# A change to a kernel

A Trainium2 kernel in raw Bass. Each change is traced through the code before it is run; then its result is given, and at the end why.

## The inputs

The reference program's inputs, by name, type and shape:

~~~text
L0_attn_x: float32 [4, 1024, 128]
L0_attn_Wq: float32 [128, 128]
L0_attn_Wk: float32 [128, 128]
L0_attn_Wv: float32 [128, 128]
L0_attn_Wo: float32 [128, 128]
L0_attn_bo: float32 [128]
L0_attn_rel_emb: float32 [17]
L0_ffn_W_in: float32 [128, 128]
L0_ffn_b_in: float32 [128]
L0_ffn_W_gate: float32 [128, 8]
L0_ffn_b_gate: float32 [8]
L0_ffn_W1: float32 [8, 128, 512]
L0_ffn_b1: float32 [8, 512]
L0_ffn_W2: float32 [8, 512, 128]
L0_ffn_b2: float32 [8, 128]
L0_ffn_W_out: float32 [128, 128]
L0_ffn_b_out: float32 [128]
~~~

## The kernel

This version passes the check below. Parts that the changes do not touch are left out, as marked.

~~~python
from contextlib import ExitStack
import concourse.bass as bass
from concourse import mybir
F32 = mybir.dt.float32
BF16 = mybir.dt.bfloat16
ALU = mybir.AluOpType
ACT = mybir.ActivationFunctionType
AXX = mybir.AxisListType.X
P = 128
BATCH = 4
SEQ = 1024
TOKENS = BATCH * SEQ
TILES = TOKENS // P
CHUNK = 512
CHUNKS = TOKENS // CHUNK
TPC = CHUNK // P
# ... lines 17 to 19 left out
HEADS = 16
HD = 8
CLIP = 16
GROUPS = HEADS // 4
QT = SEQ // P
BAND = P + CLIP
# ... lines 26 to 28 left out
SCALE = float(HD) ** -0.5
C_ID, C_SHIFT, C_NEG, C_SEL, C_QLO, C_KLO, C_ONE = 0, 128, 448, 576, 704, 705, 706
C_ALL = 707
# ... lines 32 to 44 left out
def build(nc, x, Wq, Wk, Wv, Wo, bo, rel_emb, W_in, b_in, W_gate, b_gate, W1, b1, W2, b2,
          W_out, b_out, cst, out, phases=("f1", "at", "f2")):
    ctx = ExitStack()
    with ctx:
# ... lines 49 to 52 left out
        PS = ctx.enter_context(nc.psum_tensor("PS", [P, 8, CHUNK], F32))
        bank = [PS[:, i, :] for i in range(8)]
        X = sb("X", [P, TILES, P])
        C = sb("C", [P, C_ALL])
        ident = C[:, C_ID:C_ID + P]
        ident_bf = sb("ident_bf", [P, P], BF16)
        neg_bf = sb("neg_bf", [P, P], BF16)
# ... lines 60 to 75 left out
        xn = sb("xn", [P, 2, TPC, P])
        big = sb("big", [P, 33000])
        def carve():
            at = [0]
            def take(shape, dt=F32, parts=P):
                n = 1
                for s in shape:
                    n *= s
                words = n if dt == F32 else (n + 1) // 2
                v = big[0:parts, at[0]:at[0] + words]
                at[0] += words
                assert at[0] <= 33000, at[0]
                if dt != F32:
                    v = v.bitcast(dt)
                names = " ".join(f"a{i}" for i in range(len(shape)))
                if len(shape) > 1:
                    v = v.rearrange(f"p ({names}) -> p {names}", **{f"a{i}": s for i, s in enumerate(shape)})
                return v
            return take
        take = carve()
# ... lines 96 to 100 left out
        moT = take([CHUNK])
        routeT = take([CHUNK], parts=EXPERTS)
        route_c = take([TPC, EXPERTS])
        logits, oh1, oh2, rtmp, route = (take([TILES, EXPERTS]) for _ in range(5))
        top1, top2, rt1, rt2 = (take([TILES]) for _ in range(4))
        take = carve()
        wq_hi, wq_lo, wk_hi, wk_lo = (take([GROUPS, P], BF16) for _ in range(4))
        wv_hi, wv_lo = take([P], BF16), take([P], BF16)
# ... lines 109 to 116 stand in the diff
        KM = take([2, 4, SEQ], BF16)
        T = take([QT, 4, BAND])
        TD = take([QT, 4, P])
        E = take([2, QT, 4, 32], parts=CLIP)
        mxp = take([QT, 4, 3])
        nmax, nmr = take([QT, 4]), take([QT, 4])
        M4 = take([QT, P], BF16)
# ... lines 124 to 131 stand in the diff
        wq_rep = ptw[:, 1536:2048].rearrange("p (h r) -> p h r", h=HEADS)
        wk_rep = ptw[:, 2048:2560].rearrange("p (h r) -> p h r", h=HEADS)
        s_x = sem("x_loaded")
        s_w = sem("weights_loaded")
        s_stage = sem("expert_weights_staged")
        s_hi = sem("expert_hi_ready")
        s_lo = sem("expert_lo_ready")
        s_vc = sem("vector_chain")
# ... lines 140 to 146 left out
        def link(dve, ins):
            chain[0] += 1
            ins.then_inc(s_vc, 1)
            dve.wait_ge(s_vc, chain[0])
# ... lines 151 to 156 left out
        F = {1: ffn_semaphores(1), 2: ffn_semaphores(2)}
        def dve_stats(dve, stats_sem, sd_sem):
# ... lines 159 to 170 left out
            dve.sem_inc(stats_sem, 1)
# ... lines 172 to 175 left out
            link(dve, dve.tensor_scalar(tmp1[:], tmp1[:], -0.5, 1.5, ALU.mult, ALU.add))
            link(dve, dve.tensor_tensor(rstd[:], rstd[:], tmp1[:], ALU.mult))
        def dve_normalise(dve, xn_ready, tr_full):
            with dve.Fori(0, CHUNKS // 2) as c2:
                for u in range(2):
                    dve.wait_ge(tr_full, c2 * 2 + (u + 1))
                    for k in range(TPC):
                        t = bass.ds(c2 * (2 * TPC) + (u * TPC + k), 1)
# ... lines 184 to 255 stand in the diff
                    lead = not (first and g == 0)
                    pb, pg = (b, g - 1) if g else (b - 1, GROUPS - 1)
                    for ev in slot_plan(g, lead):
                        handler(eng, ev, b, g, pb, pg, first and g == 0, first and g <= 1)
            batch(0, True)
            with eng.Fori(1, BATCH) as b:
                batch(b, False)
            for ev in TAIL:
                handler(eng, ev, BATCH, 0, BATCH - 1, GROUPS - 1, False, False)
        def attention_handlers():
            a = {s_: sem("attn_" + s_) for s_ in (
                "stats", "sd", "xn_ready", "tr_full", "xT_ready", "hi_ready", "lo_ready", "w_loaded", "w_rep", "w_hi",
# ... lines 268 to 274 stand in the diff
                return pb * (GROUPS * per) + (pg * per + k)
            def pe_h(pe, ev, b, g, pb, pg, fresh, young):
                kind = ev[0]
                par, ppar = g % 2, pg % 2
                if kind == "A":
                    ag, p = ev[1], ev[2]
                    w_h, w_l = (wq_hi, wq_lo) if p < 2 else (wk_hi, wk_lo)
                    cols = bass.ds(b * SEQ + CHUNK * (p % 2), CHUNK)
                    misc_wait(pe)
                    pe.matmul(bank[7], w_h[:, ag, :], t_hi[:, cols], start=True, stop=False)
                    pe.matmul(bank[7], w_h[:, ag, :], t_lo[:, cols], start=False, stop=False)
                    pe.matmul(bank[7], w_l[:, ag, :], t_hi[:, cols], start=False, stop=True).then_inc(a["pr_full"], 1)
                    misc_used(a["pr_ready"], at_group(b, ag, 4, p + 1))
                elif kind == "V":
                    r = ev[1]
                    misc_wait(pe)
                    for k in range(TPC):
                        tok = bass.ds(b * SEQ + P * (TPC * r + k), P)
                        o = bank[7][:, P * k:P * (k + 1)]
                        pe.matmul(o, t_hi[:, tok], wv_hi, start=(k == 0), stop=False, skip_group_check=True)
                        pe.matmul(o, t_hi[:, tok], wv_lo, start=False, stop=False, skip_group_check=True)
                        ins = pe.matmul(o, t_lo[:, tok], wv_hi, start=False, stop=True, skip_group_check=True)
# ... lines 297 to 325 stand in the diff
                    misc_wait(pe)
                    for k in range(TPC):
                        ins = pe.matmul(bank[7][:, P * k:P * (k + 1)], M4[:, TPC * r + k, :], ident_bf[:],
# ... lines 329 to 384 stand in the diff
                    misc_wait(pe)
                    for k in range(TPC):
                        ins = pe.matmul(bank[7][:, P * k:P * (k + 1)], ctxn[:, c, P * k:P * (k + 1)], wo_rep[:, pg, :],
                                        start=(k == 0), stop=True, skip_group_check=True)
                    ins.then_inc(a["o_full"], 1)
                    misc_used(a["x_added"], at_group(pb, pg, 2, c + 1))
            misc = [None]
            def misc_wait(pe):
                if misc[0] is not None:
                    pe.wait_ge(*misc[0])
            def misc_used(sem_, value):
                misc[0] = (sem_, value)
            def act_h(act, ev, b, g, pb, pg, fresh, young):
# ... lines 398 to 431 stand in the diff
                    ag, p = ev[1], ev[2]
                    pool.wait_ge(a["pr_ready"], at_group(b, ag, 4, p + 1))
                    if not (fresh and ag == 0 and p < 2):
                        pool.wait_ge(a["split_done"], at_group(b, ag, 4, p - 1))
# ... lines 436 to 448 stand in the diff
                        pool.wait_ge(a["s_full"], at_group(pb, pg, 4 * CU, 0))
                    for i in range(QT):
# ... lines 451 to 456 stand in the diff
                if kind == "AD":
# ... lines 458 to 515 stand in the diff
                        ins.then_inc(a["m_chain"], 1)
                        dve.wait_ge(a["m_chain"], at_group(pb, pg, 3, k[0]))
                    step(dve.tensor_reduce(nmax, mxp, AXX, ALU.max, negate=True))
                    step(dve.tensor_copy(m4v[:, :, :, 24], nmax))
                    step(dve.tensor_tensor(m4v[:, :, :, 25], nmax, m4v[:, :, :, 24], ALU.subtract))
                    dve.sem_inc(a["m4_ready"], 1)
                    dve.tensor_tensor(nmr, m4v[:, :, :, 24], m4v[:, :, :, 25], ALU.add).then_inc(a["nm_ready"], 1)
                elif kind == "M2":
                    for r in range(2):
                        cols = slice(CHUNK * r, CHUNK * (r + 1))
                        dve.wait_ge(a["mt_full"], at_group(pb, pg, 2, r + 1))
                        dve.tensor_tensor(QF[:, ppar, cols], bank[7], QF[:, ppar, cols],
                                          ALU.add).then_inc(a["mt_done"], 1)
# ... lines 529 to 537 stand in the diff
                    if not (young and c == 0 and pg == 0):
                        dve.wait_ge(a["x_added"], at_group(pb, pg, 2, c))
                    tiles = bass.ds(pb * QT + TPC * c, TPC)
# ... lines 541 to 551 stand in the diff
                sp.wait_ge(F[1]["x_done"], CHUNKS)
            else:
                sp.wait_ge(s_lo, 2)
            for i, w in enumerate((Wq, Wk, Wv)):
                sp.dma_start(wqkv[:, i, :], w).then_inc(a["w_loaded"], 16)
            sp.wait_ge(a["zeroed"], 1)
            for j in range(4):
                sp.dma_start(wo_rep[32 * j:32 * j + HD, :, :],
                             Wo.rearrange("(g j d) n -> j d g n", j=4, d=HD)[j]).then_inc(a["w_loaded"], 16)
        def pool_attention(pool):
# ... lines 562 to 572 left out
            pool.memset(vaug, 0.0).then_inc(a["zeroed"], 1)
            pool.wait_ge(a["zeroed"], 2)
            pool.memset(vaug[:, :, :, HD:HD + 1], 1.0).then_inc(a["zeroed"], 1)
# ... lines 576 to 581 left out
            pool.sem_inc(a["lo_ready"], 2)
            with pool.Fori(0, CHUNKS // 2) as c2:
                for u in range(2):
                    pool.wait_ge(a["hi_ready"], c2 * 2 + (u + 1))
                    cols = bass.ds(c2 * (2 * CHUNK) + u * CHUNK, CHUNK)
                    pool.tensor_tensor(t_lo[:, cols], xT32[:, u, :], t_hi[:, cols],
                                       ALU.subtract).then_inc(a["lo_ready"], 1)
            pool.wait_ge(a["band_ready"], 1)
            run_plan(pool, pool_h)
        def act_attention(act):
# ... lines 592 to 596 left out
            act.activation(wv_hi, wqkv[:, 2, :], ACT.Identity).then_inc(a["w_hi"], 1)
            with act.Fori(0, CHUNKS // 2) as c2:
                for u in range(2):
# ... lines 600 to 602 left out
                    act.activation(xT32[:, u, :], bank[u], ACT.Identity).then_inc(a["xT_ready"], 1)
                    act.wait_ge(a["xT_ready"], c1 + 2)
                    act.activation(t_hi[:, bass.ds(c2 * (2 * CHUNK) + u * CHUNK, CHUNK)], xT32[:, u, :],
                                   ACT.Identity).then_inc(a["hi_ready"], 1)
# ... lines 607 to 610 left out
        def pe_attention(pe):
            pe.sem_inc(a["tr_full"], 2)
# ... lines 613 to 621 left out
            run_plan(pe, pe_h)
        def dve_attention(dve):
            dve_stats(dve, a["stats"], a["sd"])
            dve.sem_inc(a["xT_ready"], 2)
            dve_normalise(dve, a["xn_ready"], a["tr_full"])
            dve.wait_ge(a["xn_ready"], CHUNKS)
            dve.tensor_tensor(X[:], X[:], bo_bc[:].unsqueeze(1).to_broadcast([P, TILES, P]),
# ... lines 629 to 636 stand in the diff
                ind = C[:, C_SHIFT + 144 + dist:C_SHIFT + 144 + dist + BAND]
                link(dve, dve.scalar_tensor_tensor(out=A, in0=ind, scalar=rel_diff[:, dist:dist + 1], in1=A,
# ... lines 639 to 645 stand in the diff
            link(dve, dve.tensor_tensor(A[:, CLIP:], A[:, CLIP:], m2, ALU.add))
            dve.sem_inc(a["band_ready"], 1)
            dve.wait_ge(a["w_hi"], 1)
            for lo, hi, src in ((wq_lo, wq_hi, wq_rep), (wk_lo, wk_hi, wk_rep)):
                dve.tensor_tensor(lo.rearrange("p g c -> p (g c)"), src.rearrange("p h r -> p (h r)"),
                                  hi.rearrange("p g c -> p (g c)"), ALU.subtract)
            dve.tensor_tensor(wv_lo, wqkv[:, 2, :], wv_hi, ALU.subtract).then_inc(a["w_lo"], 1)
# ... lines 653 to 655 left out
            dve.wait_ge(a["x_added"], BATCH * GROUPS * 2)
        @block.sync
        def _(sp):
            sp.dma_start(C[:], cst).then_inc(s_w, 16)
# ... lines 660 to 679 left out
            last = F[2] if "f2" in phases else None
            for c in range(CHUNKS):
                if last:
                    sp.wait_ge(last["x_done"], c + 1)
# ... lines 684 to 686 left out
                sp.dma_start(out[b, CHUNK * r:CHUNK * (r + 1), :].rearrange("(t p) d -> p t d", p=P),
                             X[:, TPC * c:TPC * (c + 1), :]).then_inc(s_out, 16)
            sp.wait_ge(s_out, 16 * CHUNKS)
        N_W = 16 * 11
        def dve_ffn(dve, f, n):
# ... lines 692 to 708 left out
            dve.tensor_tensor(rt1, top2, top1, ALU.subtract).then_inc(f["rt_d"], 1)
# ... lines 710 to 716 left out
            dve.sem_inc(f["fa_full"], 1)
            dve.sem_inc(f["acc_chain"], 2)
            with dve.Fori(0, CHUNKS) as c:
# ... lines 720 to 723 left out
                for e in range(EXPERTS + 1):
                    if e < EXPERTS:
                        s = e % 2
                        dve.wait_ge(f["dn_full"], c * EXPERTS + (e + 1))
                        for ht in range(HT):
# ... lines 729 to 734 left out
                            dve.tensor_tensor(mid_lo[:, s, ht, :], mid32[:, ht, :], mid_hi[:, s, ht, :],
                                              ALU.subtract).then_inc(f["lo_done"], 1)
                    if e > 0:
# ... lines 738 to 741 left out
                        for k in range(TPC):
# ... lines 743 to 745 left out
                            else:
                                ins = dve.scalar_tensor_tensor(out=acc[:, k, :], in0=y[:, k, :],
# ... lines 748 to 751 left out
                dve.tensor_tensor(Xc, Xc, half_b_out[:].unsqueeze(1).to_broadcast([P, TPC, P]),
                                  ALU.add).then_inc(f["fa_chain"], 1)
                dve.wait_ge(f["fa_chain"], c + 1)
                dve.wait_ge(f["fb_full"], c + 1)
                dve.scalar_tensor_tensor(out=Xc, in0=bank[7].rearrange("p (t d) -> p t d", t=TPC),
                                         scalar=0.5, in1=Xc, op0=ALU.mult, op1=ALU.add).then_inc(f["x_done"], 1)
            dve.wait_ge(f["x_done"], CHUNKS)
        def act_ffn(act, f, n):
            act.wait_ge(f["stats"], 1)
            act.activation(tmp0[:], var[:], ACT.Sqrt).then_inc(f["sd"], 1)
            with act.Fori(0, CHUNKS // 2) as c2:
                for u in range(2):
# ... lines 764 to 766 left out
                    act.activation(xnT[:, u, :], bank[u], ACT.Identity).then_inc(f["xnT_ready"], 1)
# ... lines 768 to 799 left out
        def pe_transpose_chunk(pe, u, xn_ready, tr_full, c1):
            pe.wait_ge(xn_ready, c1)
            for k in range(TPC):
                ins = pe.matmul(bank[u][:, P * k:P * (k + 1)], xn[:, u, k, :], ident, start=(k == 0), stop=True,
                                is_transpose=True, skip_group_check=True)
            ins.then_inc(tr_full, 1)
        def pe_ffn(pe, f, n):
# ... lines 807 to 828 left out
            with pe.Fori(0, CHUNKS) as c:
                cols = bass.ds(c * CHUNK, CHUNK)
# ... lines 831 to 835 left out
                for e in range(EXPERTS + 1):
# ... lines 837 to 845 left out
                    if e > 0:
# ... lines 847 to 850 left out
                        for k in range(TPC):
                            tok = slice(P * k, P * (k + 1))
                            for ht in range(HT):
                                m_h, m_l = mid_hi[:, s, ht, tok], mid_lo[:, s, ht, tok]
                                o = bank[4 + s][:, tok]
                                pe.matmul(o, m_h, w2_hi[:, d, ht, :], start=(k == 0 and ht == 0), stop=False,
                                          skip_group_check=True)
                                pe.matmul(o, m_h, w2_lo[:, d, ht, :], start=False, stop=False,
                                          skip_group_check=True)
                                ins = pe.matmul(o, m_l, w2_hi[:, d, ht, :], start=False, stop=(ht == HT - 1),
                                                skip_group_check=True)
# ... lines 862 to 865 left out
                for k in range(TPC):
                    ins = pe.matmul(bank[6][:, P * k:P * (k + 1)], acc[:, k, :], ident, start=False, stop=True,
                                    skip_group_check=True)
# ... lines 869 to 875 left out
        def pool_ffn(pool, f):
            pool.sem_inc(f["lo_ready"], 2)
            with pool.Fori(0, CHUNKS // 2) as c2:
                for u in range(2):
                    pool.wait_ge(f["hi_ready"], c2 * 2 + (u + 1))
                    cols = bass.ds(c2 * (2 * CHUNK) + u * CHUNK, CHUNK)
# ... lines 882 to 943 left out
def kernel(**inputs):
# ... lines 945 to 950 left out
    for name in _INS:
        a = _np.ascontiguousarray(inputs[name])
        arrays[f"in_{name}"] = a
        args.append(nc.dram_tensor(f"in_{name}", a.shape, _mybir.dt.from_np(a.dtype), kind="ExternalInput").ap())
    c = consts()
    arrays["consts"] = c
    args.append(nc.dram_tensor("consts", c.shape, _mybir.dt.float32, kind="ExternalInput").ap())
    args.append(nc.dram_tensor("out_0", (BATCH, SEQ, P), _mybir.dt.float32, kind="ExternalOutput").ap())
# ... lines 959 to 961 left out
~~~

## The check

Each version is built for the chip and then run in the instruction-level simulator with its race detector on. The run must end, and the outputs must be finite and agree with the reference within bounds. A version can fail by a data race, a semaphore race, a deadlock, NaN or inf, wrong values, a read of memory that it has not written, or a refusal by the build. The simulator fills memory that was never written with NaN and refuses most reads of bytes that still belong to an earlier tile. The race detector takes semaphore waits and drains, with what follows from them, as order. Queue order serves between TensorE's matmuls and transposes, except in the row-tile case below; on another engine it does not order a compute instruction's write after an earlier compute instruction's read, whatever the distance. It also counts as data races, when nothing orders them, two engines on one PSUM bank and 32-partition quadrant, reads included; two matmuls from different row tiles of one tiling mode into one bank and quadrant; and two Pool instructions in which different Q7 cores both read or both write the same 16 partitions, the cores being counted from each operand's start partition. A wait on an engine's compute instruction covers its earlier compute instructions. Most reads of SBUF or PSUM bytes last written under another tensor's name are refused, padding included.

## Change 1, to the kernel above

~~~diff
--- before.py
+++ after.py
@@ -109,8 +109,9 @@
         wo_rep = take([GROUPS, P])
         A = take([BAND])
         D = take([CLIP])
-        sq_far, sq_band = take([1]), take([1])
-        pr32 = take([2, CHUNK])
+        sq_far = take([1])
+        pr_far, pr_band = take([2, CHUNK]), take([2, CHUNK])
+        sum_rows = C[:, C_ID:C_ID + P].rearrange("p (j r) -> p j r", r=32)[:, :, HD]
         part_far, part_band = take([2, CHUNK], BF16), take([2, CHUNK], BF16)
         QF, QB = take([2, SEQ], BF16), take([2, SEQ], BF16)
         Kfull = take([2, CHUNK], BF16)
@@ -124,8 +125,9 @@
         PT = take([2, 4, CHUNK])
         vaug = take([QT, HEADS, 32])
         cs = take([CHUNK])
-        crec = take([CHUNK])
-        ctxn = take([2, CHUNK])
+        rexp = take([CHUNK])
+        rec = take([4 * TPC])
+        ctxn = xn[:].rearrange("p s k d -> p s (k d)")
         ptw = PT.rearrange("p a b c -> p (a b c)")
         xT32 = ptw[:, 0:2 * CHUNK].rearrange("p (s c) -> p s c", s=2)
         wqkv = ptw[:, 1024:1024 + 3 * P].rearrange("p (w n) -> p w n", w=3)
@@ -184,72 +186,70 @@
                         ins = dve.tensor_scalar(xn[:, u, k, :], X[:, t, :].rearrange("p a d -> p (a d)"), mean[:, t], rstd[:, t],
                                                 ALU.subtract, ALU.mult)
                     ins.then_inc(xn_ready, 1)
-        B_UNITS = [(i, u) for i in range(QT) for u in range(2)]
         def b_steps(i):
             far = max(P * i - CLIP, 0)
             if far + BAND <= CHUNK:
                 return [(0, far, True)]
             cut = min(far, CHUNK)
             return [(0, cut, False), (cut, far, True)]
-        B_COUNT = []
-        n = 0
-        for i in range(QT):
-            B_COUNT.append(n)
-            n += len(b_steps(i))
-        B_PER = n
+        FILLS = [(i, u, n) for i in range(QT) for n in range(len(b_steps(i))) for u in range(2)]
+        B_COUNT = [sum(len(b_steps(m)) for m in range(i)) for i in range(QT)]
+        B_PER = sum(len(b_steps(i)) for i in range(QT))
         C_UNITS = [(c, k) for c in range(SEQ // CHUNK) for k in range(TPC * (c + 1))]
         CU = len(C_UNITS)
+        def c_events(per_unit):
+            ev = []
+            for n in range(CU):
+                ev += [("S", n, 0), "b", ("S", n, 1)]
+                if n:
+                    ev.append(("PV", n - 1))
+                if n == 4:
+                    ev.append(("CS", 0))
+                ev.append(("S", n, 2))
+                if per_unit == 2 or n % 2:
+                    ev.append("b")
+                ev.append(("S", n, 3))
+                ev += {5: [("N", 0)], 6: [("N2", 0)], 8: [("O", 0)]}.get(n, [])
+            return ev
         def slot_plan(g, lead):
+            a_own = [[("A", 0, 0)], [("A", 0, 1), ("AD", 0, 0)], [("A", 0, 2), ("AD", 0, 1)],
+                     [("A", 0, 3), ("AD", 0, 2)], [("AD", 0, 3)]] if g == 0 else []
+            a_next = [[("A", g + 1, 0)], [("A", g + 1, 1), ("AD", g + 1, 0)], [("A", g + 1, 2), ("AD", g + 1, 1)],
+                      [("A", g + 1, 3), ("AD", g + 1, 2)], [("AD", g + 1, 3)]] if g < GROUPS - 1 else [[]] * 5
             ev = []
-            pieces = [("A", g, p) for p in range(4)] if g == 0 else []
-            cs_ = {}
             if lead:
-                ev.append(("M",))
+                if g == 0:
+                    ev += [("M",)] + a_own[0] + [("M2",)]
+                    c = c_events(2)
+                    k = c.index(("S", 3, 0))
+                    head, rest = [e for e in c[:k] if e != "b"], c[k:]
+                    cuts = [c_ for c_ in (0, 4, 8, 12)]
+                    for m in range(4):
+                        ev += head[cuts[m]:cuts[m] + 4 if m < 3 else len(head)] + a_own[m + 1]
+                    ev += rest
+                else:
+                    ev += [("M",), "b", "b", ("M2",)] + c_events(1)
+                ev += [("PV", CU - 1), ("CS", 1)] + a_next[0] + ["b", ("N", 1), "b"] + a_next[1] + [("N2", 1), "b"] \
+                    + a_next[2] + [("O", 1), "b"] + a_next[3] + ["b"] + a_next[4]
+            else:
+                for p in a_own:
+                    ev += p
+                for k in range(len(FILLS)):
+                    ev.append("b")
+                    if k >= len(FILLS) - 5:
+                        ev += a_next[k - len(FILLS) + 5]
+            fills, out_ = list(FILLS), []
+            for e in ev:
+                if e != "b":
+                    out_.append(e)
+                elif fills:
+                    out_.append(("B",) + fills.pop(0))
+            out_ += [("B",) + f_ for f_ in fills]
             if g == 0:
-                for p in range(4):
-                    ev.append(pieces[p])
-                    if p:
-                        ev.append(("AD", g, p - 1))
-                    if lead and p == 0:
-                        ev.append(("M2",))
-                    if lead and p:
-                        ev.append(("C", p - 1))
-                ev.append(("AD", g, 3))
-                nxt = 3
-            else:
-                nxt = 0
-            for k, (i, u) in enumerate(B_UNITS):
-                ev.append(("B", i, u))
-                if g > 0 and k == 0:
-                    ev.append(("M2",))
-                if lead and nxt <= CU and (g == 0 or k > 0):
-                    ev.append(("C", nxt))
-                    if nxt == 6:
-                        ev.append(("N", 0))
-                    if nxt == 7:
-                        ev.append(("O", 0))
-                    nxt += 1
-                elif lead and nxt == CU + 1:
-                    ev.append(("N", 1))
-                    nxt += 1
-                elif lead and nxt == CU + 2:
-                    ev.append(("O", 1))
-                    nxt += 1
-                if g < GROUPS - 1 and k >= 12:
-                    ev.append(("A", g + 1, k - 12))
-                    if k > 12:
-                        ev.append(("AD", g + 1, k - 13))
-            while lead and nxt <= CU + 2:
-                ev.append([("C", CU), ("N", 1), ("O", 1)][nxt - CU])
-                nxt += 1
-            if g < GROUPS - 1:
-                ev.append(("AD", g + 1, 3))
-            if g == 0:
-                ev += [("V", 0), ("V", 1)]
-            return ev
-        TAIL = [("M",), ("M2",)] + [e for n in range(CU + 1) for e in
-                                    [("C", n)] + ([("N", 0)] if n == 6 else []) + ([("O", 0)] if n == 7 else [])] \
-            + [("N", 1), ("O", 1)]
+                out_ += [("V", 0), ("V", 1)]
+            return out_
+        TAIL = [("M",), ("M2",)] + [e for e in c_events(1) if e != "b"] \
+            + [("PV", CU - 1), ("CS", 1), ("N", 1), ("N2", 1), ("O", 1)]
         def run_plan(eng, handler):
             def batch(b, first):
                 for g in range(GROUPS):
@@ -268,7 +268,7 @@
                 "w_lo", "zeroed", "band_chain", "band_ready", "bo_added", "pr_full", "pr_ready", "split_done",
                 "part_ready", "q_ready", "k_ready", "v_full", "v_ready", "t_ready", "mx_done", "m_chain", "m4_ready",
                 "nm_ready", "mt_full", "mt_done", "td_ready", "s_full", "exp_done", "pv_done", "cs_ready", "den_full",
-                "rec_ready", "ctxn_ready", "o_full", "x_added", "pool_steps")}
+                "rec_ready", "rexp_ready", "rb_full", "ctxn_ready", "o_full", "x_added", "pool_steps")}
             a["b_full"] = [sem(f"attn_b_full{u}") for u in range(2)]
             a["b_free"] = [sem(f"attn_b_free{u}") for u in range(2)]
             def at_group(pb, pg, per, k):
@@ -297,29 +297,29 @@
                     ins.then_inc(a["v_full"], 1)
                     misc_used(a["v_ready"], b * 2 + (r + 1))
                 elif kind == "B":
-                    i, u = ev[1], ev[2]
+                    i, u, n = ev[1:]
                     if i == 0 and u == 0:
                         pe.wait_ge(a["k_ready"], at_group(b, g, 2, 2))
                         pe.wait_ge(a["q_ready"], at_group(b, g, 2, 2))
-                    for n, (k0, k1, band) in enumerate(b_steps(i)):
-                        cnt = B_COUNT[i] + n
-                        if not (fresh and cnt == 0):
-                            pe.wait_ge(a["b_free"][u], at_group(b, g, B_PER, cnt))
-                        far = k1 - k0
-                        for j in (2 * u, 2 * u + 1):
-                            bk = bank[j]
-                            qs = slice(P * i, P * (i + 1))
-                            if band:
-                                pe.matmul(bk[:, far + (CLIP if i else 0):far + (BAND if i else P)], ident_bf[:], neg_bf[:],
-                                          start=True, stop=False, skip_group_check=True)
-                            if far:
-                                ins = pe.matmul(bk[:, 0:far], QF[:, par, qs], KM[:, par, j, k0:k1],
-                                                start=not band, stop=True, skip_group_check=True)
-                            if band:
-                                ins = pe.matmul(bk[:, far:far + (BAND if i else P)], QB[:, par, qs],
-                                                KM[:, par, j, k1:k1 + (BAND if i else P)], start=False, stop=True,
-                                                skip_group_check=True)
-                        ins.then_inc(a["b_full"][u], 1)
+                    k0, k1, band = b_steps(i)[n]
+                    cnt = B_COUNT[i] + n
+                    if not (fresh and cnt == 0):
+                        pe.wait_ge(a["b_free"][u], at_group(b, g, B_PER, cnt))
+                    far = k1 - k0
+                    w = BAND if i else P
+                    for j in (2 * u, 2 * u + 1):
+                        bk = bank[j]
+                        qs = slice(P * i, P * (i + 1))
+                        if band:
+                            pe.matmul(bk[:, far + w - P:far + w], ident_bf[:], neg_bf[:],
+                                      start=True, stop=False, skip_group_check=True)
+                        if far:
+                            ins = pe.matmul(bk[:, 0:far], QF[:, par, qs], KM[:, par, j, k0:k1],
+                                            start=not band, stop=True, skip_group_check=True)
+                        if band:
+                            ins = pe.matmul(bk[:, far:far + w], QB[:, par, qs], KM[:, par, j, k1:k1 + w],
+                                            start=False, stop=True, skip_group_check=True)
+                    ins.then_inc(a["b_full"][u], 1)
                 elif kind in ("M", "M2"):
                     r = 0 if kind == "M" else 1
                     pe.wait_ge(a["m4_ready"], at_group(pb, pg, 1, 1))
@@ -329,56 +329,66 @@
                                         start=(k == 0), stop=True, skip_group_check=True)
                     ins.then_inc(a["mt_full"], 1)
                     misc_used(a["mt_done"], at_group(pb, pg, 2, r + 1))
-                elif kind == "C":
+                elif kind == "S":
+                    n, j = ev[1:]
+                    c, kt = C_UNITS[n]
+                    off = max(CHUNK * c, P * kt) - CHUNK * c
+                    diag = P * kt >= CHUNK * c
+                    if kt == 0 and j == 0:
+                        pe.wait_ge(a["mt_done"], at_group(pb, pg, 2, c + 1))
+                    if diag and j == 0:
+                        pe.wait_ge(a["td_ready"], at_group(pb, pg, QT, kt + 1))
+                    idx = 4 * n + j
+                    bk = bank[4 + idx % 2]
+                    if not (young and idx < 2 and pg == 0):
+                        pe.wait_ge(a["exp_done"], at_group(pb, pg, 4 * CU, idx - 1))
+                    far = off
+                    if diag:
+                        ins = pe.matmul(bk[:, off:off + P], TD[:, kt, j, :], ident, start=True, stop=True,
+                                        is_transpose=True, skip_group_check=True)
+                        far = off + P
+                    if far < CHUNK:
+                        ins = pe.matmul(bk[:, far:], KM[:, ppar, j, P * kt:P * (kt + 1)],
+                                        QF[:, ppar, CHUNK * c + far:CHUNK * (c + 1)], start=not diag, stop=True,
+                                        skip_group_check=True)
+                    nq = P * (kt + 1) - CHUNK * c
+                    if 0 <= nq < CHUNK:
+                        ins = pe.matmul(bk[96:128, nq:nq + CLIP], E[:, ppar, kt + 1, j, :], ident[0:CLIP, 0:CLIP],
+                                        start=False, stop=True, skip_group_check=True)
+                    ins.then_inc(a["s_full"], 1)
+                elif kind == "PV":
                     n = ev[1]
-                    if n < CU:
-                        c, kt = C_UNITS[n]
-                        q0 = max(CHUNK * c, P * kt)
-                        off = q0 - CHUNK * c
-                        diag = P * kt >= CHUNK * c
-                        if kt == 0:
-                            pe.wait_ge(a["mt_done"], at_group(pb, pg, 2, c + 1))
-                        if diag:
-                            pe.wait_ge(a["td_ready"], at_group(pb, pg, QT, kt + 1))
-                        for j in range(4):
-                            idx = 4 * n + j
-                            bk = bank[4 + idx % 2]
-                            if not (young and idx < 2 and pg == 0):
-                                pe.wait_ge(a["exp_done"], at_group(pb, pg, 4 * CU, idx - 1))
-                            far = off
-                            if diag:
-                                ins = pe.matmul(bk[:, off:off + P], TD[:, kt, j, :], ident, start=True, stop=True,
-                                                is_transpose=True, skip_group_check=True)
-                                far = off + P
-                            if far < CHUNK:
-                                ins = pe.matmul(bk[:, far:], KM[:, ppar, j, P * kt:P * (kt + 1)],
-                                                QF[:, ppar, CHUNK * c + far:CHUNK * (c + 1)], start=not diag, stop=True,
-                                                skip_group_check=True)
-                            nq = P * (kt + 1) - CHUNK * c
-                            if 0 <= nq < CHUNK:
-                                ins = pe.matmul(bk[96:128, nq:nq + CLIP], E[:, ppar, kt + 1, j, :], ident[0:CLIP, 0:CLIP],
-                                                start=False, stop=True, skip_group_check=True)
-                            ins.then_inc(a["s_full"], 1)
-                    if n > 0:
-                        c, kt = C_UNITS[n - 1]
-                        off = max(CHUNK * c, P * kt) - CHUNK * c
-                        pe.wait_ge(a["exp_done"], at_group(pb, pg, 4 * CU, 4 * n))
-                        if n == 1:
-                            pe.wait_ge(a["v_ready"], pb * 2 + 2)
-                        if kt == 0 and not (young and c == 0 and pg == 0):
-                            pe.wait_ge(a["cs_ready"], at_group(pb, pg, 2, c))
-                        last = kt == TPC * (c + 1) - 1
-                        for j in range(4):
-                            ins = pe.matmul(bank[6][32 * j:32 * (j + 1), off:], vaug[:, kt, 4 * pg + j, :],
-                                            PT[:, (n - 1) % 2, j, off:], start=(kt == 0), stop=last,
-                                            skip_group_check=True)
-                        ins.then_inc(a["pv_done"], 1)
+                    c, kt = C_UNITS[n]
+                    off = max(CHUNK * c, P * kt) - CHUNK * c
+                    pe.wait_ge(a["exp_done"], at_group(pb, pg, 4 * CU, 4 * n + 4))
+                    if n == 0:
+                        pe.wait_ge(a["v_ready"], pb * 2 + 2)
+                    if kt == 0 and not (young and c == 0 and pg == 0):
+                        pe.wait_ge(a["cs_ready"], at_group(pb, pg, 2, c))
+                    last = kt == TPC * (c + 1) - 1
+                    for j in range(4):
+                        ins = pe.matmul(bank[6][32 * j:32 * (j + 1), off:], vaug[:, kt, 4 * pg + j, :],
+                                        PT[:, n % 2, j, off:], start=(kt == 0), stop=last,
+                                        skip_group_check=True)
+                    ins.then_inc(a["pv_done"], 1)
                 elif kind == "N":
                     c = ev[1]
                     pe.wait_ge(a["cs_ready"], at_group(pb, pg, 2, c + 1))
                     misc_wait(pe)
-                    pe.matmul(bank[7], C[:, C_SEL:C_SEL + P], cs, start=True, stop=True).then_inc(a["den_full"], 1)
+                    for k in range(TPC):
+                        ins = pe.matmul(bank[7][:, 4 * k:4 * k + 4], cs[:, P * k:P * (k + 1)], sum_rows,
+                                        start=(k == 0), stop=True, skip_group_check=True)
+                    ins.then_inc(a["den_full"], 1)
                     misc_used(a["rec_ready"], at_group(pb, pg, 2, c + 1))
+                elif kind == "N2":
+                    c = ev[1]
+                    pe.wait_ge(a["rexp_ready"], at_group(pb, pg, 2, c + 1))
+                    misc_wait(pe)
+                    for k in range(TPC):
+                        ins = pe.matmul(bank[7][:, P * k:P * (k + 1)], rexp[:, P * k:P * (k + 1)], ident,
+                                        start=(k == 0), stop=True, is_transpose=True, skip_group_check=True)
+                    ins.then_inc(a["rb_full"], 1)
+                    misc_used(a["ctxn_ready"], at_group(pb, pg, 2, c + 1))
                 elif kind == "O":
                     c = ev[1]
                     pe.wait_ge(a["ctxn_ready"], at_group(pb, pg, 2, c + 1))
@@ -398,34 +408,45 @@
                 kind = ev[0]
                 if kind == "A":
                     ag, p = ev[1], ev[2]
+                    s = p % 2
                     act.wait_ge(a["pr_full"], at_group(b, ag, 4, p + 1))
                     if not (fresh and ag == 0 and p < 2):
                         act.wait_ge(a["split_done"], at_group(b, ag, 4, p - 1))
-                    act.activation(pr32[:, p % 2, :], bank[7], ACT.Identity).then_inc(a["pr_ready"], 1)
+                    if p < 2:
+                        act.activation(pr_band[:, s, :], bank[7], ACT.Identity, scale=SCALE)
+                        act.activation(pr_far[:, s, :], bank[7], ACT.Identity, scale=sq_far).then_inc(a["pr_ready"], 1)
+                    else:
+                        act.activation(pr_far[:, s, :], bank[7], ACT.Identity).then_inc(a["pr_ready"], 1)
                 elif kind == "V":
                     r = ev[1]
                     act.wait_ge(a["v_full"], b * 2 + (r + 1))
                     act.activation(vaug[:, TPC * r:TPC * (r + 1), :, 0:HD].rearrange("p t h d -> p (t h) d"),
                                    bank[7].rearrange("p (th d) -> p th d", d=HD),
                                    ACT.Identity).then_inc(a["v_ready"], 1)
-                elif kind == "C":
-                    n = ev[1]
-                    if n in (5, CU):
-                        c = 0 if n == 5 else 1
-                        act.wait_ge(a["pv_done"], at_group(pb, pg, CU, 4 if c == 0 else CU))
-                        if not (young and c == 0 and pg == 0):
-                            act.wait_ge(a["ctxn_ready"], at_group(pb, pg, 2, c))
-                        act.activation(cs, bank[6], ACT.Identity).then_inc(a["cs_ready"], 1)
-                    if n < CU:
-                        c, kt = C_UNITS[n]
-                        off = max(CHUNK * c, P * kt) - CHUNK * c
-                        if not (young and n < 2 and pg == 0):
-                            act.wait_ge(a["pv_done"], at_group(pb, pg, CU, n - 1))
-                        for j in range(4):
-                            idx = 4 * n + j
-                            act.wait_ge(a["s_full"], at_group(pb, pg, 4 * CU, idx + 1))
-                            act.activation(PT[:, n % 2, j, off:], bank[4 + idx % 2][:, off:],
-                                           ACT.Exp).then_inc(a["exp_done"], 1)
+                elif kind == "CS":
+                    c = ev[1]
+                    act.wait_ge(a["pv_done"], at_group(pb, pg, CU, 4 if c == 0 else CU))
+                    if not (young and c == 0 and pg == 0):
+                        act.wait_ge(a["ctxn_ready"], at_group(pb, pg, 2, c))
+                    act.activation(cs, bank[6], ACT.Identity).then_inc(a["cs_ready"], 1)
+                elif kind == "N2":
+                    c = ev[1]
+                    act.wait_ge(a["rec_ready"], at_group(pb, pg, 2, c + 1))
+                    if not (young and c == 0 and pg == 0):
+                        act.wait_ge(a["rb_full"], at_group(pb, pg, 2, c))
+                    act.activation(rexp.rearrange("p (k r) -> p k r", r=32),
+                                   rec.unsqueeze(2).to_broadcast([P, 4 * TPC, 32]),
+                                   ACT.Identity).then_inc(a["rexp_ready"], 1)
+                elif kind == "S":
+                    n, j = ev[1:]
+                    c, kt = C_UNITS[n]
+                    off = max(CHUNK * c, P * kt) - CHUNK * c
+                    if j == 0 and not (young and n < 2 and pg == 0):
+                        act.wait_ge(a["pv_done"], at_group(pb, pg, CU, n - 1))
+                    idx = 4 * n + j
+                    act.wait_ge(a["s_full"], at_group(pb, pg, 4 * CU, idx + 1))
+                    act.activation(PT[:, n % 2, j, off:], bank[4 + idx % 2][:, off:],
+                                   ACT.Exp).then_inc(a["exp_done"], 1)
             def pool_h(pool, ev, b, g, pb, pg, fresh, young):
                 kind = ev[0]
                 if kind == "A":
@@ -436,13 +457,23 @@
                     pool.sem_inc(a["pool_steps"], 1)
                     s = p % 2
                     if p < 2:
-                        pool.tensor_scalar(part_far[:, s, :], pr32[:, s, :], sq_far, C[:, C_QLO:C_QLO + 1],
-                                           ALU.mult, ALU.mult)
-                        pool.tensor_scalar(part_band[:, s, :], pr32[:, s, :], sq_band, C[:, C_QLO:C_QLO + 1],
-                                           ALU.mult, ALU.mult).then_inc(a["part_ready"], 1)
+                        pool.tensor_scalar(part_far[:, s, :], pr_far[:, s, :], C[:, C_QLO:C_QLO + 1], 0.0,
+                                           ALU.mult, ALU.add)
+                        pool.tensor_scalar(part_band[:, s, :], pr_band[:, s, :], C[:, C_QLO:C_QLO + 1], 0.0,
+                                           ALU.mult, ALU.add).then_inc(a["part_ready"], 1)
+                        pool.wait_ge(a["part_ready"], at_group(b, ag, 4, p + 1))
+                        cols, apar = slice(CHUNK * s, CHUNK * (s + 1)), ag % 2
+                        pool.tensor_tensor(QF[:, apar, cols], pr_far[:, s, :], part_far[:, s, :], ALU.subtract)
+                        pool.tensor_tensor(QB[:, apar, cols], pr_band[:, s, :], part_band[:, s, :],
+                                           ALU.subtract).then_inc(a["split_done"], 1)
                     else:
-                        pool.tensor_scalar(part_far[:, s, :], pr32[:, s, :], C[:, C_KLO:C_KLO + 1],
+                        pool.tensor_scalar(part_far[:, s, :], pr_far[:, s, :], C[:, C_KLO:C_KLO + 1],
                                            C[:, C_ONE:C_ONE + 1], ALU.mult, ALU.add).then_inc(a["part_ready"], 1)
+                        pool.wait_ge(a["part_ready"], at_group(b, ag, 4, p + 1))
+                        if not (fresh and ag == 0):
+                            pool.wait_ge(a["k_ready"], at_group(b, ag, 2, p - 3))
+                        pool.tensor_tensor(Kfull[:, s, :], pr_far[:, s, :], part_far[:, s, :],
+                                           ALU.subtract).then_inc(a["split_done"], 1)
                 elif kind == "M":
                     pool.wait_ge(a["nm_ready"], at_group(pb, pg, 1, 1))
                     if not (young and pg == 0):
@@ -451,6 +482,11 @@
                         pool.tensor_tensor(TD[:, i, :, :], T[:, i, :, CLIP:],
                                            nmr[:, i, :].unsqueeze(2).to_broadcast([P, 4, P]),
                                            ALU.add).then_inc(a["td_ready"], 1)
+            def band_max(dve, b, g, i):
+                lo = 0 if i else CLIP
+                for u in range(2):
+                    dve.wait_ge(a["b_free"][u], at_group(b, g, B_PER, B_COUNT[i] + len(b_steps(i))))
+                dve.tensor_reduce(mxp[:, i, :, 2], T[:, i, :, lo:], AXX, ALU.max).then_inc(a["mx_done"], 1)
             def dve_h(dve, ev, b, g, pb, pg, fresh, young):
                 kind = ev[0]
                 par, ppar = g % 2, pg % 2
@@ -458,58 +494,44 @@
                     ag, p = ev[1], ev[2]
                     s, apar = p % 2, ag % 2
                     cols = slice(CHUNK * s, CHUNK * (s + 1))
-                    dve.wait_ge(a["part_ready"], at_group(b, ag, 4, p + 1))
-                    if p < 2:
-                        dve.scalar_tensor_tensor(out=QF[:, apar, cols], in0=pr32[:, s, :], scalar=sq_far,
-                                                 in1=part_far[:, s, :], op0=ALU.mult, op1=ALU.subtract)
-                        dve.scalar_tensor_tensor(out=QB[:, apar, cols], in0=pr32[:, s, :], scalar=sq_band,
-                                                 in1=part_band[:, s, :], op0=ALU.mult,
-                                                 op1=ALU.subtract).then_inc(a["split_done"], 1)
-                        dve.wait_ge(a["split_done"], at_group(b, ag, 4, p + 1))
-                        dve.sem_inc(a["q_ready"], 1)
-                    else:
-                        dve.tensor_tensor(Kfull[:, s, :], pr32[:, s, :], part_far[:, s, :],
-                                          ALU.subtract).then_inc(a["split_done"], 1)
+                    if p >= 2:
                         dve.wait_ge(a["split_done"], at_group(b, ag, 4, p + 1))
                         for j in range(4):
                             rows = slice(32 * j, 32 * (j + 1))
                             ins = dve.tensor_copy(KM[rows, apar, j, cols], Kfull[rows, s, :])
                         ins.then_inc(a["k_ready"], 1)
                 elif kind == "B":
-                    i, u = ev[1], ev[2]
+                    i, u, n = ev[1:]
                     pair = PS[:, 2 * u:2 * u + 2, :]
                     js = slice(2 * u, 2 * u + 2)
-                    for n, (k0, k1, band) in enumerate(b_steps(i)):
-                        cnt = B_COUNT[i] + n
-                        far = k1 - k0
-                        dve.wait_ge(a["b_full"][u], at_group(b, g, B_PER, cnt + 1))
-                        if not band:
-                            dve.tensor_reduce(mxp[:, i, js, 0], pair[:, :, 0:far], AXX,
-                                              ALU.max).then_inc(a["b_free"][u], 1)
-                            continue
-                        lo = 0 if i else CLIP
-                        w = BAND - lo
-                        if not fresh:
-                            dve.wait_ge(a["td_ready"], at_group(b, g, QT, i + 1 - QT))
-                        if i:
-                            dve.tensor_tensor(E[:, par, i, js, CLIP:], pair[0:CLIP, :, far:far + CLIP],
-                                              D[0:CLIP, :].unsqueeze(1).to_broadcast([CLIP, 2, CLIP]), ALU.mult)
-                        ins = dve.tensor_tensor(T[:, i, js, lo:], pair[:, :, far:far + w],
-                                                A[:, lo:].unsqueeze(1).to_broadcast([P, 2, w]), ALU.mult)
-                        if far:
-                            ins.then_inc(a["t_ready"], 1)
-                            dve.tensor_reduce(mxp[:, i, js, 1], pair[:, :, 0:far], AXX,
-                                              ALU.max).then_inc(a["b_free"][u], 1)
-                        else:
-                            ins.then_inc(a["b_free"][u], 1)
-                        if far:
-                            dve.wait_ge(a["t_ready"], at_group(b, g, 2 * T_PER, T_AT[i] + u + 1))
-                        else:
-                            dve.wait_ge(a["b_free"][u], at_group(b, g, B_PER, cnt + 1))
-                        dve.tensor_reduce(mxp[:, i, js, 2], T[:, i, js, lo:], AXX, ALU.max).then_inc(a["mx_done"], 1)
+                    k0, k1, band = b_steps(i)[n]
+                    cnt = B_COUNT[i] + n
+                    far = k1 - k0
+                    dve.wait_ge(a["b_full"][u], at_group(b, g, B_PER, cnt + 1))
+                    if not band:
+                        dve.tensor_reduce(mxp[:, i, js, 0], pair[:, :, 0:far], AXX,
+                                          ALU.max).then_inc(a["b_free"][u], 1)
+                        return
+                    lo = 0 if i else CLIP
+                    w = BAND - lo
+                    if not fresh and u == 0:
+                        dve.wait_ge(a["td_ready"], at_group(b, g, QT, i + 1 - QT))
+                    if i:
+                        dve.tensor_tensor(E[:, par, i, js, CLIP:], pair[0:CLIP, :, far:far + CLIP],
+                                          D[0:CLIP, :].unsqueeze(1).to_broadcast([CLIP, 2, CLIP]), ALU.mult)
+                    if far:
+                        dve.tensor_reduce(mxp[:, i, js, 1], pair[:, :, 0:far], AXX, ALU.max)
+                    dve.tensor_tensor(T[:, i, js, lo:], pair[:, :, far:far + w],
+                                      A[:, lo:].unsqueeze(1).to_broadcast([P, 2, w]),
+                                      ALU.mult).then_inc(a["b_free"][u], 1)
+                    if u == 1 and i:
+                        band_max(dve, b, g, i - 1)
+                    if u == 1 and i == QT - 1:
+                        dve.wait_ge(a["b_free"][u], at_group(b, g, B_PER, cnt + 1))
+                        band_max(dve, b, g, i)
                 elif kind == "M":
                     k = [0]
-                    dve.wait_ge(a["mx_done"], at_group(pb, pg, 2 * QT, 2 * QT))
+                    dve.wait_ge(a["mx_done"], at_group(pb, pg, QT, QT))
                     m4v = M4.rearrange("p t (j r) -> p t j r", r=32)
                     def step(ins):
                         k[0] += 1
@@ -529,9 +551,13 @@
                 elif kind == "N":
                     c = ev[1]
                     dve.wait_ge(a["den_full"], at_group(pb, pg, 2, c + 1))
-                    dve.reciprocal(crec, bank[7]).then_inc(a["rec_ready"], 1)
-                    dve.wait_ge(a["rec_ready"], at_group(pb, pg, 2, c + 1))
-                    dve.tensor_tensor(ctxn[:, c, :], cs, crec, ALU.mult).then_inc(a["ctxn_ready"], 1)
+                    if not (young and c == 0 and pg == 0):
+                        dve.wait_ge(a["rexp_ready"], at_group(pb, pg, 2, c))
+                    dve.reciprocal(rec, bank[7][:, 0:4 * TPC]).then_inc(a["rec_ready"], 1)
+                elif kind == "N2":
+                    c = ev[1]
+                    dve.wait_ge(a["rb_full"], at_group(pb, pg, 2, c + 1))
+                    dve.tensor_tensor(ctxn[:, c, :], bank[7], cs, ALU.mult).then_inc(a["ctxn_ready"], 1)
                 elif kind == "O":
                     c = ev[1]
                     dve.wait_ge(a["o_full"], at_group(pb, pg, 2, c + 1))
@@ -541,11 +567,6 @@
                     dve.tensor_tensor(X[:, tiles, :], bank[7].rearrange("p (t d) -> p t d", t=TPC), X[:, tiles, :],
                                       ALU.add).then_inc(a["x_added"], 1)
             return a, pe_h, act_h, pool_h, dve_h
-        T_AT, n = [], 0
-        for i in range(QT):
-            T_AT.append(n)
-            n += 2 * (b_steps(i)[-1][1] - b_steps(i)[-1][0] > 0)
-        T_PER = n // 2
         a, pe_h, act_h, pool_h, dve_h = attention_handlers() if "at" in phases else (None,) * 5
         def sp_attention(sp):
             if "f1" in phases:
@@ -629,8 +650,7 @@
                               ALU.add).then_inc(a["bo_added"], 1)
             dve.wait_ge(a["bo_added"], 1)
             link(dve, dve.tensor_scalar(sq_far, rel_bc[:, CLIP:CLIP + 1], SCALE, None, ALU.mult))
-            link(dve, dve.memset(sq_band, SCALE))
-            rel_diff = crec[:, 0:CLIP]
+            rel_diff = rexp[:, 0:CLIP]
             link(dve, dve.tensor_scalar(rel_diff, rel_bc[:, 0:CLIP], rel_bc[:, CLIP:CLIP + 1], None, ALU.subtract))
             link(dve, dve.memset(A, 0.0))
             for dist in range(CLIP):
@@ -639,7 +659,7 @@
                                                    op0=ALU.mult, op1=ALU.add))
             link(dve, dve.tensor_copy(D, A[:, 0:CLIP]))
             link(dve, dve.tensor_scalar(A, A, rel_bc[:, CLIP:CLIP + 1], None, ALU.add))
-            msk, m2 = crec[:, 0:P], crec[:, P:2 * P]
+            msk, m2 = rexp[:, 0:P], rexp[:, P:2 * P]
             link(dve, dve.tensor_scalar(msk, C[:, C_NEG:C_NEG + P], 0.0, None, ALU.is_lt))
             link(dve, dve.tensor_scalar(m2, A[:, CLIP:], -1.0, 1.0, ALU.mult, ALU.add))
             link(dve, dve.tensor_tensor(m2, m2, msk, ALU.mult))
~~~

### Trace

1. The hunks in order.
 - Carve: `sq_band`, `pr32`, `crec` and the carved `ctxn` go. `pr_far`, `pr_band`, `rexp` and `rec` come. `ctxn` becomes a view of `xn`, and `sum_rows` a view of `C`.
 - Plan: `FILLS`, `c_events`, `slot_plan` and `TAIL` replace the `B_UNITS`/`C` order.
 - Semaphores: `rexp_ready` and `rb_full` are added; `q_ready` stays in the list.
 - PE: "B" takes one step per event, "C" splits into "S" and "PV", "N" becomes four narrow matmuls, and "N2" transposes `rexp` into bank 7.
 - ACT: two scaled evacuations per Q piece, plus "CS", "N2" and "S".
 - Pool: it now writes `QF`, `QB` and `Kfull`, incrementing `split_done`.
 - DVE: `band_max` is added, "AD" is cut down to K, "B" is reordered, `mx_done` counts QT per group, and "N"/"N2" are new.
 - Setup: the `sq_band` memset goes; `rel_diff`, `msk` and `m2` move to `rexp`; `T_AT`/`T_PER` go.

2. Space, since `take` asserts 33000 words. The second carve runs as follows: weights 4·256 + 2·64 = 1152, `wo_rep` 1664, `A` 1808, `D` 1824, `sq_far` 1825, `pr_far` and `pr_band` 3873, parts 4897, `QF` and `QB` 6945, `Kfull` 7457, `KM` 11553, `T` 16161, `TD` 20257, `E` 22305, `mxp` 22401, `nmax` and `nmr` 22465, `M4` 22977, `PT` 27073, `vaug` 31169, `cs` 31681, `rexp` 32193, `rec` 32209. That is below 33000. Offsets become odd in words but stay multiples of 4 bytes, so element alignment holds.

3. Plan counts. `b_steps` gives one step for i = 0..3 (i = 3: far 368, 368 + 144 = 512) and two for i = 4..7, so `B_PER` = 12 and `FILLS` has 24 entries. Any leftovers are appended by `out_ += [("B",) + f_ for f_ in fills]`. For each u, the order of cnt is 0..11 on both PE and DVE, so the `b_full[u]`/`b_free[u]` values line up.

4. Is `sq_far` written before ACT reads it as a scale? DVE writes it in setup, ahead of `wq_lo`, and `w_lo` is incremented by the later `wv_lo` subtract. PE "A" reads `w_l`. The line on which PE waits for `w_lo` is not printed (613 to 621), but that read predates the change. ACT then follows `pr_full`. No fault shows here.

5. `pr_far`/`pr_band` reuse. ACT for p = 2 overwrites `pr_far` slot 0 after `split_done` ≥ 1, which Pool's p = 0 `QB` subtract raises behind its `QF` subtract. For p = 0 of the next group the bound is 4g − 1, the previous p = 2. Pool waits on `part_ready` ≥ 4g + p + 1 before reading its own part buffers. Closed.

6. Who now tells PE that Q is ready? PE "B" keeps, as context,
 `pe.wait_ge(a["k_ready"], at_group(b, g, 2, 2))` and
 `pe.wait_ge(a["q_ready"], at_group(b, g, 2, 2))` under `if i == 0 and u == 0`.
 With b = 0, g = 0 both thresholds are 0·8 + 0 + 2 = 2.
 The old "AD" ran `dve.sem_inc(a["q_ready"], 1)` for p = 0 and p = 1, two per group. The diff removes that line together with its `p < 2` branch. The new "AD" has only `if p >= 2:`, which ends in `then_inc(a["k_ready"], 1)`.
 Does the Pool branch that took over carry the increment? Its p < 2 arm ends `pool.tensor_tensor(QB[:, apar, cols], ..., ALU.subtract).then_inc(a["split_done"], 1)`, and its increments are `pool_steps`, `part_ready` and `split_done` only. ACT "A" raises `pr_ready`; DVE "M2", which also writes `QF`, raises `mt_done`.
 Could an omitted line raise it? The omitted lines are unchanged. In the old code two increments per group met 2 per group exactly, which left setup nothing to supply. A fixed surplus of 2 there, such as `lo_ready` gets, could not reach the last threshold, 3·8 + 3·2 + 2 = 32, either. So `q_ready` stays at 0 on the printed lines.

7. Following it from the start. In batch 0, group 0, `lead` is False, so the plan opens A 0; A 1, AD 0; A 2, AD 1; A 3, AD 2; AD 3. PE issues its four projections against `misc_wait` on `pr_ready`, which ACT meets. Pool raises `split_done` to 4. DVE does nothing for AD 0 and AD 1, and raises `k_ready` to 2 in AD 2 and AD 3. Then comes ("B", 0, 0, 0): PE passes `k_ready` ≥ 2 and stops at `q_ready` ≥ 2 with the value 0. DVE stops at its `b_full[0]` ≥ 1. ACT waits on `pr_full` for A(1, 0), which lies behind PE's blocked wait. Pool waits on `pr_ready`, and SP on the final output condition. Nothing left in flight can raise `q_ready`. This holds on every schedule.

8. Could a race precede the stop? `QF`/`QB` in group 0 have Pool as sole writer so far, and no PE read has occurred. `Kfull` is written by Pool and copied by DVE after `split_done`; in later groups Pool waits on `k_ready`. `rexp` in setup is touched by DVE alone under `link`. Pool's operands start at partition 0 and stay on the same cores. ACT reads bank 7 between `pr_full` and `pr_ready`, and PE writes it again only afterwards. Nothing earlier is found.

9. Remaining places, briefly.
 - `band_max` is called for 0..6 by the u = 1 events of i = 1..7 and for 7 at the end. That is eight `mx_done`, matching `at_group(pb, pg, QT, QT)`.
 - The `mxp` column 1 reduce now carries no increment, but it precedes the T write whose `b_free` covers it, so PE does not overwrite the bank during that read.
 - `T` reuse waits on `td_ready` at u = 0, and u = 1 follows on the same queue behind that wait.
 - "N" gives `cs`ᵀ·`sum_rows`, the denominators as [128, 16]. "N2" repeats each reciprocal 32 times and transposes it back, matching 32j rows of `cs`.
 - ACT's `rexp` rewrite waits on the previous `rb_full`, and `rec` on the previous `rexp_ready`.

10. Weighing. The new dataflow is otherwise guarded, but the handover of Q from DVE to Pool drops the sole visible producer of `q_ready` while its consumer remains. The Trainium skill's page on debugging hangs names an unsatisfiable semaphore wait as a usual kernel-level cause. The forecast is that PE stalls at the first "B" event and the run never ends.

Verdict before the run: it deadlocks (chance of passing: 3 in 100).

### Result

The version deadlocked.

~~~text
DeadlockException: Deadlock detected!
simulate(): machine quiescent with 48 timeline(s) still parked — deadlock:
  core 0 I-1455: parked on SemWait { wait: SyncWait { sync_type: semaphore, id: 212, ant_name: Some("attn_b_full0"), wait_mode: sem_ge_imm, wait_value: Some(1), wait_reg: None }, receive_overhead_ns: 7 }
  core 0 I-221: parked on SemWait { wait: SyncWait { sync_type: semaphore, id: 185, ant_name: Some("attn_pr_ready"), wait_mode: sem_ge_imm, wait_value: Some(5), wait_reg: None }, receive_overhead_ns: 8 }
  core 0 I-3807: parked on SemWait { wait: SyncWait { sync_type: semaphore, id: 184, ant_name: Some("attn_pr_full"), wait_mode: sem_ge_imm, wait_value: Some(5), wait_reg: None }, receive_overhead_ns: 4 }
[cut]
~~~

## Trying a fix

Step 6 found it: `q_ready` lost its producer. DVE's `attn_b_full0` ≥ 1 (I-1455) and the waits for 5 on `attn_pr_ready` and `attn_pr_full` are its consequences; PE's own line is cut. PE must wait on `split_done`, which Pool's final Q write raises.

~~~diff
--- before.py
+++ after.py
@@ -301,5 +301,5 @@
                     if i == 0 and u == 0:
                         pe.wait_ge(a["k_ready"], at_group(b, g, 2, 2))
-                        pe.wait_ge(a["q_ready"], at_group(b, g, 2, 2))
+                        pe.wait_ge(a["split_done"], at_group(b, g, 4, 2))
                     k0, k1, band = b_steps(i)[n]
                     cnt = B_COUNT[i] + n
~~~

`split_done` rises four times per group, so 4g + 2 within a batch covers both Q pieces. Pool raises it in order, and its later increments follow the counted ones, so no semaphore race is expected. Space and plan counts stay unchanged. The stop hid the whole "S", "PV", "N" and "N2" path, whose waits appear ordered when recounted; unprinted setup lines and numeric bounds are the remaining risk. Chance of passing: 84 in 100.

The patched version passed the check.

The run confirms that the wait for 2 on `q_ready` was the stall and that the newly reached "S", "PV", "N" and "N2" path passes the check; it was not run on a chip. The patch cures the fault and adds no order that the version did not already have. "PE must wait on `split_done`" is too strong: the kept `k_ready` wait already orders both Q writes before "B". The names `q_ready` and `t_ready`, which no printed line uses any more, could leave the list.

## Why change 1 failed

The deciding rule comes from the code: a wait that no increment can meet never ends. Before the change, DVE's `p < 2` branch waited on `split_done` and then raised `q_ready`, twice per group, so the wait in "B" was always met. A chip would hang too; the Trainium skill's page on debugging hangs names unsatisfiable semaphore waits as a cause.

The trace in hindsight. The forecast was right, by the right cause. Step 6 decided it, and step 7's chain matches the message. Recounted: the carve ends at 32209 words, `B_PER` is 12, `FILLS` has 24 entries, and the last threshold is 32.

Step 4 rested on left-out lines for PE's `w_lo` wait, and step 6 set the omitted lines aside by a count. The patched version keeps those omitted lines and replaces only the `q_ready` wait, and it passes. So they did not bring `q_ready` to the 2 that it needed, and the simulator found no fault in the order that step 4 assumed or in the code that steps 5, 8 and 9 examined.

To carry over. When a change moves a producer's work to another engine and deletes the old branch, list each semaphore that branch incremented and check that every wait left on it still has an increment.
